# A change to a kernel

A Trainium2 kernel in raw Bass. Each change is traced through the code before it is run; then its result is given, and at the end why.

## The inputs

From the reference program:

~~~python
kernel_name = 'mk_adaln_d1_jaxref_r2_1c199f'
~~~

The reference program's inputs, by name, type and shape:

~~~text
L0_attn_x: float32 [1, 8192, 512]
L0_attn_Wq: float32 [1024, 512]
L0_attn_Wk: float32 [1024, 512]
L0_attn_Wv: float32 [1024, 512]
L0_attn_Wo: float32 [512, 1024]
L0_attn_Wg: float32 [1024, 512]
L0_attn_Wog: float32 [1024, 512]
L0_attn_Wd: float32 [16, 512]
L0_attn_bd: float32 [16]
L0_attn_norm_w: float32 [1024]
L0_ffn_W_r: float32 [512, 512]
L0_ffn_W_k: float32 [512, 512]
L0_ffn_W_v: float32 [512, 512]
L0_ffn_mu_r: float32 [512]
L0_ffn_mu_k: float32 [512]
L0_c: float32 [1, 512]
L0_wmod: float32 [512, 3072]
~~~

## The kernel

This version passes the check below. Parts that the changes do not touch are left out, as marked.

~~~python
from contextlib import ExitStack
import concourse.bass as bass
from concourse import mybir
F32 = mybir.dt.float32
F32R = mybir.dt.float32r
ALU = mybir.AluOpType
ACT = mybir.ActivationFunctionType
P = 128
DM = 512
HID = 1024
H = 16
DH = HID // H
TOK = 8192
CH = 128
NC = 2
T = NC * CH
NT = TOK // T
KD = DM // P
NP = HID // P
LN_EPS = 1e-5
RMS_EPS = 1.1920928955078125e-07
SA, CA, GA, SB, CB, GB = range(6)
def hold(eng, sem, value):
    if isinstance(value, int) and value <= 0:
        return
    eng.wait_ge(sem, value)
def signals(nc, ctx, prefix, names):
    return {n: ctx.enter_context(nc.semaphore(f"{prefix}_{n}")) for n in names.split()}
# ... lines 29 to 32 left out
def norm_parts(nc, ctx, name, sets):
    n = {"s": signals(nc, ctx, name, "x stats mv var_eps rstd xn")}
    for part, shape in (("x", [P, NC, DM]), ("stats", [P, sets, NC, 6]), ("mv", [P, sets, NC, 2]),
                        ("var_eps", [P, sets, NC]), ("rstd", [P, sets, NC])):
        n[part] = ctx.enter_context(nc.sbuf_tensor(f"{name}_norm_{part}", shape, F32))
    return n
def prepare(nc, t, jobs, name, norm=None, x_first=None, first=None):
    NS, NB = 4, 4
    is_mod = [len(job) == 2 for job in jobs]
    scales = [not m and job[1] is not None for m, job in zip(is_mod, jobs)]
    before = lambda flags, n: sum(flags[:n])
    banks_before = lambda n: 4 * (n - before(is_mod, n))
# ... lines 45 to 55 stand in the diff
            NV = 2 * KD + NP
            wd_rows = ctx.enter_context(nc.sbuf_tensor("wd_rows", [H, DM], F32))
            vec_rows = ctx.enter_context(nc.sbuf_tensor("vec_rows", [NV, P], F32))
            c_col = ctx.enter_context(nc.sbuf_tensor("c_col", [P, KD], F32))
            silu = ctx.enter_context(nc.sbuf_tensor("silu", [P, 3, KD], F32))
            wd_ps = ctx.enter_context(nc.psum_tensor("wd_ps", [P, 512], F32))
        block = ctx.enter_context(nc.Block())
        @block.sync
        def _(sp):
            for n, job in enumerate(jobs):
                if n >= NS:
                    m = n - NS
                    if scales[m]:
                        sp.wait_ge(s["scaled"], before(scales, m + 1))
                    else:
                        sp.wait_ge(s["read"], m + 1)
                sp.dma_start(stage[n % NS][:, :, :], job[0]).then_inc(loaded[n % NS], 16)
                if n == 1 and norm:
                    sp.dma_start(norm["x"][:, :, :], x_first).then_inc(norm["s"]["x"], 16)
                if n == 0 and first:
                    sp.dma_start(c_col[:, :], first["c"].rearrange("a (p t) -> (a p) t", t=KD)).then_inc(s["small"], 16)
                    sp.dma_start(wd_rows[:, :], first["wd"]).then_inc(s["small"], 16)
                    for vec, r0, rows in (("mu_r", 0, KD), ("mu_k", KD, KD), ("norm_w", 2 * KD, NP)):
                        sp.dma_start(vec_rows[r0:r0 + rows, :],
# ... lines 80 to 82 left out
        def _(pe):
            if first:
                pe.wait_ge(s["masks"], 1)
            for n, job in enumerate(jobs):
                if is_mod[n]:
                    m = before(is_mod, n)
                    pe.wait_ge(s["sum"], KD * (m + 1))
                    hold(pe, s["mod_out"], m - 1)
                    for b in range(KD):
                        last = nc.tensor.matmul(mod_ps[m % 2][:, b:b + 1], sums[:, m % 2, b * P:(b + 1) * P],
                                                t["ones"][:, 0:1], start=True, stop=True)
                    last.then_inc(s["read"], 1)
                    continue
                if scales[n]:
                    pe.wait_ge(s["scaled"], before(scales, n + 1))
                else:
                    pe.wait_ge(loaded[n % NS], 16 * (n // NS + 1))
                src = scaled if scales[n] else stage[n % NS]
                for k in range(4):
                    m = banks_before(n) + k
                    hold(pe, s["lo"], m - NB + 1)
# ... lines 104 to 106 left out
                    if k < 3:
                        last.then_inc(s["turned"], 1)
                last.then_inc(s["read"], 1)
# ... lines 110 to 116 left out
        def bank_ready(eng, n, k):
            if k < 3:
                eng.wait_ge(s["turned"], 3 * (n - before(is_mod, n)) + k + 1)
            else:
                eng.wait_ge(s["read"], n + 1)
        @block.gpsimd
        def _(pool):
            if first:
                pool.wait_ge(s["filled"], 1)
                one = t["ones"][:, :]
                nc.gpsimd.affine_select(out=t["ident"][:, :], in_=one, compare_op=ALU.is_equal, fill=0.0, base=0,
                                        pattern=[[-1, P]], channel_multiplier=1)
                nc.gpsimd.affine_select(out=t["upto"][:, :], in_=one, compare_op=ALU.is_ge, fill=0.0, base=0,
                                        pattern=[[1, P]], channel_multiplier=-1)
                nc.gpsimd.affine_select(out=t["after"][:, :], in_=one, compare_op=ALU.is_gt, fill=0.0, base=0,
                                        pattern=[[-1, P]], channel_multiplier=1).then_inc(s["masks"], 1)
            if norm:
                pool.wait_ge(norm["s"]["var_eps"], 1)
                nc.gpsimd.tensor_tensor(norm["rstd"][:, 0, :], norm["var_eps"][:, 0, :], t["minus_half"][:, 0:NC],
# ... lines 136 to 143 stand in the diff
                        pool.wait_ge(s["read"], earlier[-1] + 1)
                    for r in range(4):
                        last = nc.gpsimd.tensor_scalar(scaled[:, r, :], stage[n % NS][:, r, :], job[1][:, r:r + 1],
                                                       1.0, ALU.mult, ALU.mult)
                    last.then_inc(s["scaled"], 1)
        @block.scalar
        def _(act):
# ... lines 151 to 154 left out
            for n, job in enumerate(jobs):
                if is_mod[n]:
                    continue
                for k, (hi, _, col_scale) in enumerate(job[2]):
                    m = banks_before(n) + k
                    bank_ready(act, n, k)
                    if col_scale is None:
                        nc.scalar.copy(hi, bank[m % NB][:, :]).then_inc(s["hi"], 1)
                    else:
                        nc.scalar.activation(hi, bank[m % NB][:, :], ACT.Copy, scale=col_scale).then_inc(s["hi"], 1)
        @block.vector
        def _(dve):
            if first:
                nc.vector.memset(t["half"][:, :], 0.5)
                nc.vector.memset(t["ones"][:, :], 1.0).then_inc(s["filled"], 1)
                nc.vector.memset(t["minus_half"][:, :], -0.5)
                nc.vector.memset(t["zeros"][:, :], 0.0)
                dve.wait_ge(s["exp"], 1)
                nc.vector.tensor_scalar(silu[:, 1, :], silu[:, 0, :], 1.0, None, ALU.add).then_inc(s["one"], 1)
                dve.wait_ge(s["one"], 1)
                nc.vector.reciprocal(silu[:, 2, :], silu[:, 1, :]).then_inc(s["one"], 1)
                dve.wait_ge(s["one"], 2)
# ... lines 177 to 200 stand in the diff
                    dve.wait_ge(norm["s"]["x"], 16)
                    for c in range(NC):
                        last = nc.vector.bn_stats(norm["stats"][:, 0, c, :], norm["x"][:, c, :])
                    last.then_inc(norm["s"]["stats"], 1)
                    dve.wait_ge(norm["s"]["stats"], 1)
                    for c in range(NC):
                        last = nc.vector.bn_aggr(norm["mv"][:, 0, c, :], norm["stats"][:, 0, c, :])
                    last.then_inc(norm["s"]["mv"], 1)
                    dve.wait_ge(norm["s"]["mv"], 1)
                    nc.vector.tensor_scalar(norm["var_eps"][:, 0, :], norm["mv"][:, 0, :, 1], LN_EPS, None,
                                            ALU.add).then_inc(norm["s"]["var_eps"], 1)
                if n == 4 and norm:
                    dve.wait_ge(norm["s"]["rstd"], 1)
                    for c in range(NC):
                        nc.vector.tensor_scalar(norm["x"][:, c, :], norm["x"][:, c, :], norm["mv"][:, 0, c, 0:1],
                                                norm["rstd"][:, 0, c:c + 1], ALU.subtract,
                                                ALU.mult).then_inc(norm["s"]["xn"], 1)
                if is_mod[n]:
                    m = before(is_mod, n)
                    dve.wait_ge(loaded[n % NS], 16 * (n // NS + 1))
                    for k in range(KD):
                        rows, weight = stage[n % NS][:, k, :], t["silu_c"][:, k:k + 1]
                        if k == 0:
                            if first:
                                dve.wait_ge(s["silu"], 1)
                            nc.vector.tensor_scalar(sums[:, m % 2, :], rows, weight, None, ALU.mult).then_inc(s["sum"], 1)
                        else:
                            dve.wait_ge(s["sum"], KD * m + k)
                            nc.vector.scalar_tensor_tensor(out=sums[:, m % 2, :], in0=rows, scalar=weight, in1=sums[:, m % 2, :],
                                                           op0=ALU.mult, op1=ALU.add).then_inc(s["sum"], 1)
                    if unfinished is not None:
                        finish_mod(unfinished)
                    unfinished = n
                    continue
                if unfinished is not None:
                    finish_mod(unfinished)
                    unfinished = None
                for k, (hi, lo, col_scale) in enumerate(job[2]):
                    m = banks_before(n) + k
                    dve.wait_ge(s["hi"], m + 1)
                    if col_scale is None:
                        nc.vector.tensor_tensor(lo, bank[m % NB][:, :], hi.bitcast(F32),
                                                ALU.subtract).then_inc(s["lo"], 1)
                    else:
                        nc.vector.scalar_tensor_tensor(out=lo, in0=bank[m % NB][:, :], scalar=col_scale,
                                                       in1=hi.bitcast(F32), op0=ALU.mult,
                                                       op1=ALU.subtract).then_inc(s["lo"], 1)
                if n == 1 and first:
# ... lines 249 to 254 left out
                    nc.vector.tensor_copy(t["mu"][:, :, :],
                                          vecs[:, 0:2 * KD].rearrange("p (m k) -> p m k", m=2)).then_inc(s["mu"], 1)
                    nc.vector.tensor_copy(t["norm_w"][:, :], vecs[:, 2 * KD:])
                    dve.wait_ge(s["mu"], 1)
                    nc.vector.tensor_scalar(t["one_minus_mu"][:, :, :], t["mu"][:, :, :], -1.0, 1.0, ALU.mult, ALU.add)
KINDS = "gqk"
VZ = (512 + H) // 2
USES = [(kind, b) for b in range(4) for kind in KINDS] + [("v", b) for b in range(4)]
# ... lines 263 to 269 stand in the diff
        def ps(name, shape):
            return ctx.enter_context(nc.psum_tensor(name, shape, F32))
        x = norm["x"]
        hT = sb("hT", [P, KD, T])
        h_hi = sb("h_hi", [P, KD, T], F32R)
        h_lo = sb("h_lo", [P, KD, T], F32R)
        q = sb("q", [P, NP, T])
        kg = sb("kg", [P, NP, T])
        v = sb("v", [P, NC, HID])
        o = sb("o", [P, 2, NC, CH])
        prob = sb("prob", [P, 2, 4, CH])
# ... lines 281 to 283 left out
        state = sb("state", [P, NP, DH])
        held = sb("held", [P, 2, DH])
        mid = sb("mid", [P, 2, DH])
        kw = sb("kw", [P, NC, P])
        qg = sb("qg", [P, 2, T])
        grown = sb("grown", [P, 2, T])
        gate = sb("gate", [P, 2, T])
        stats, mv, var_eps, rstd = (norm[part][:, 0] for part in ("stats", "mv", "var_eps", "rstd"))
        zt = sb("zt", [P, 3, NC, H])
        cum_out = sb("cum_out", [2 * NC * H, CH])
        w_new = sb("w_new", [P, 4, NC * H])
# ... lines 295 to 300 stand in the diff
        psO, psN = psP[:, :, 0, :], psP[0:2 * NC * H, 0, 1, :]
# ... lines 302 to 309 stand in the diff
        grow = [ctx.enter_context(nc.semaphore(f"a_grow{n}")) for n in range(2)]
        block = ctx.enter_context(nc.Block())
        def evacuated(eng, i, u):
            if u < 0:
                i, u = i - 1, u + NU
                if isinstance(i, int) and i < 0:
                    return
            kind, b = USES[u]
            if kind == "k":
                hold(eng, s["k"], NP * i + b + 1)
            else:
                hold(eng, s["by_act"], NA * i + BY_ACT.index(USES[u]) + 1)
# ... lines 322 to 324 left out
            return NA * i + BY_ACT.index(use) + 1
        def spread_rows(sp, i, p):
            hold(sp, s["e"], NP * i + p - 3)
            sp.dma_start(cum_rows[:, p % 4, :, :].rearrange("p (h c) t -> p h (c t)", h=2),
                         cum_b[i, 0, 2 * p:2 * p + 2, :].unsqueeze(0).to_broadcast([P, 2, T])
                         ).then_inc(spread[p % 4], 16)
        def grow_rows(sp, i, p):
            hold(sp, s["qg"], NP * i + p - 1)
# ... lines 333 to 344 stand in the diff
                if gla and p + 4 < NP:
                    spread_rows(sp, j, p + 4)
                if gla and p + 2 < NP:
                    grow_rows(sp, j, p + 2)
                if p == 7 and proj:
                    sp.wait_ge(s["n_rows"], 16 * (i + 1))
                    for pair in range(4):
                        spread_rows(sp, i, pair)
                    for pair in range(2):
                        grow_rows(sp, i, pair)
                if gla and (p > 0 or not opens):
                    store_o(sp, j if p else j - 1, (p - 1) % NP)
                if p == 6 and proj:
                    sp.wait_ge(s["n_out"], i + 1)
                    sp.dma_start(cum_v[i], cum_out[:, :]).then_inc(s["n_rows"], 16)
                if p == 0 and proj:
                    sp.wait_ge(s["h_lo"], KD * (i + 1))
                    for part, h in enumerate((h_hi, h_lo)):
                        sp.dma_start(h_v[i, :, part, :, :], h[:, :, :].bitcast(F32)).then_inc(s["h_kept"], 16)
        @block.sync
# ... lines 365 to 370 stand in the diff
                sp_tile(sp, i, True, True, 2)
            sp_tile(sp, NT - 2, True, True, 1)
            sp_tile(sp, NT - 1, True, True, 0)
            sp_tile(sp, NT, True, False, 0)
            store_o(sp, NT - 1, NP - 1)
            for n in range(2):
                sp.wait_ge(store[n], 16 * NP // 2 * NT)
            sp.wait_ge(s["h_kept"], 32 * NT)
        def project(i, kind, b, pe, turns_decay=False):
# ... lines 380 to 382 left out
            for k in range(KD):
                if u == 0:
                    pe.wait_ge(s["h_lo"], KD * i + k + 1)
                if kind == "v":
                    c, at, n = (b // 2, b % 2 * VZ, VZ) if b < 4 else (b - 4, 0, 512)
                    hh, hl = (a[:, k, c * CH:(c + 1) * CH] for a in (h_hi, h_lo))
                    wh, wl = (a[:, k, at:at + n] for a in W["v0" if b < 4 else "v1"])
                    last = three_passes(nc, bank[:, 0:n], hh, hl, wh, wl, k == 0, k == KD - 1)
                else:
                    wh, wl = (a[:, k, b * P:(b + 1) * P] for a in W[kind])
# ... lines 393 to 396 left out
            last.then_inc(s["proj"], 1)
# ... lines 398 to 406 left out
        def weigh_v(pe, n, p):
            pe.wait_ge(s["prob"], n + 1)
            pe.wait_ge(s["mid"], n + 1)
            pe.wait_ge(s["held"], n + 1)
            pe.wait_ge(s["qg"], n + 1)
            hold(pe, s["o"], n)
            for c in range(NC):
                for h in range(2):
                    side = (h + c) % 2
                    nc.tensor.matmul(psO[side * DH:(side + 1) * DH, h, :], v[:, c, p * P + h * DH:p * P + (h + 1) * DH],
                                     prob[:, p % 2, 2 * h + c, :], start=True, stop=False, tile_position=(0, side * DH))
        def add_held(pe, p):
            for c, s_in in enumerate((held, mid)):
                for h in range(2):
                    r, side = slice(h * DH, (h + 1) * DH), (h + c) % 2
                    last = nc.tensor.matmul(psO[side * DH:(side + 1) * DH, h, :], s_in[r, p % 2, :],
# ... lines 423 to 432 stand in the diff
                    pe.wait_ge(s["k"], n + 1)
                    hold(pe, s["prob"], n)
                    for c in range(NC):
                        last = nc.tensor.transpose(psX[:, c, :], kg[:, p, c * CH:(c + 1) * CH], t["ident"][:, :])
                    last.then_inc(s["kT"], 1)
                if p == 6 and proj:
                    pe.wait_ge(s["g_raw"], i + 1)
                    pe.wait_ge(s["hT"], KD * (i + 2 if prep else i + 1))
                    for n3, m in enumerate(("upto", "after", "ones")):
# ... lines 442 to 444 left out
                if p == 0 and gla:
                    project(j, "v", 4, pe)
                if p > 0 and proj:
                    project(i, "g", p - 1, pe)
                if gla:
                    if p > 0 or not opens:
                        if p == 7 and proj:
                            pe.wait_ge(s["n_out"], i + 1)
                        weigh_v(pe, n - 1, (p - 1) % NP)
                    pe.wait_ge(s["kw"], n + 1)
                    hold(pe, s["state"], n)
                    pe.wait_ge(s["by_act"], act_done(j, ("q", p)))
                    pe.wait_ge(s["by_act"], act_done(j, ("v", 5 if p > 3 else 3)))
                    for c in range(NC):
                        for h in range(2):
                            r = slice(h * DH, (h + 1) * DH)
                            last = nc.tensor.matmul(psK[r, c, :], kw[:, c, r],
                                                    v[:, c, p * P + h * DH:p * P + (h + 1) * DH],
                                                    start=True, stop=True, tile_position=(0, h * DH))
                    last.then_inc(s["inc"], 1)
                    for c in range(NC):
                        for b in range(2):
                            for h in range(2):
                                r, rows = slice(h * DH, (h + 1) * DH), slice(b * DH, (b + 1) * DH)
                                last = nc.tensor.matmul(psS[rows, h, c, :], kg[r, p, c * CH + b * DH:c * CH + (b + 1) * DH],
                                                        q[r, p, c * CH:(c + 1) * CH], start=True, stop=True,
                                                        tile_position=(h * DH, b * DH))
                    last.then_inc(s["score"], 1)
                    if p > 0 or not opens:
                        add_held(pe, (p - 1) % NP)
                if p == 0 and gla:
                    project(j, "v", 5, pe)
                if p > 0 and proj:
                    project(i, "q", p - 1, pe)
                    if p == 6:
                        pe.wait_ge(s["w_new"], i + 1)
                        if gla:
                            hold(pe, s["o"], n)
                    project(i, "k", p - 1, pe, p == 6)
                if p == 4 and proj:
                    for b in range(4):
                        project(i, "v", b, pe)
            if proj:
# ... lines 488 to 501 left out
        def affine_h(act, n):
            hold(act, s["h_lo"], KD * n)
            for k in range(KD):
                act.wait_ge(s["xT"], KD * n + 2 * (k // 2) + 2)
                nc.scalar.activation(hT[:, k, :], psT[:, k, :], ACT.Identity, bias=t["mod"][:, SA, k:k + 1],
                                     scale=t["ca1"][:, k:k + 1]).then_inc(s["hT"], 1)
        def round_h(act, i):
            act.wait_ge(s["hT"], KD * (i + 1))
            hold(act, s["proj"], NU * i)
# ... lines 511 to 513 left out
        def copy_v(act, i, b):
            bank = psJ[USES.index(("v", b)) % 2]
            act.wait_ge(s["proj"], proj_done(i, ("v", b)))
            hold(act, s["gla"], NP * (i - 1) + (4 if b < 4 else 8))
# ... lines 518 to 524 left out
            last.then_inc(s["by_act"], 1)
        def copy_g(act, i, b):
            act.wait_ge(s["proj"], proj_done(i, ("g", b)))
            hold(act, s["k"], NP * i + b - 1)
            nc.scalar.activation(gate[:, b % 2, :], psJ[USES.index(("g", b)) % 2][:, 0:T], ACT.Tanh,
                                 scale=0.5).then_inc(s["by_act"], 1)
# ... lines 531 to 535 left out
        def copy_q(act, i, b):
            act.wait_ge(s["proj"], proj_done(i, ("q", b)))
            hold(act, s["score"], NP * (i - 1) + b + 1)
            hold(act, s["qg"], NP * (i - 1) + b + 1)
            nc.scalar.copy(q[:, b, :], psJ[USES.index(("q", b)) % 2][:, 0:T]).then_inc(s["by_act"], 1)
        def turn_decay(act, i):
            act.wait_ge(s["cum"], i + 1)
            hold(act, s["cur"], i)
# ... lines 544 to 546 left out
        def keep_state(act, j, p):
            n = NP * j + p
            hold(act, s["state"], n + 1 - NP)
            hold(act, s["gla"], n - 1)
            nc.scalar.copy(held[:, p % 2, :], state[:, p, :]).then_inc(s["held"], 1)
        def copy_o(act, n, p, j):
            act.wait_ge(s["gla"], n + 1)
            hold(act, store[p % 2], 16 * (NP // 2 * j + p // 2))
            nc.scalar.copy(o[:, p % 2, :, :], psO[:, :, :]).then_inc(s["o"], 1)
        def act_tile(act, i, gla, proj, prep, opens=False):
            j = i - 1
            for p in range(NP):
                n = NP * j + p
                if gla:
                    act.wait_ge(s["mask"], n + 1)
                    hold(act, s["gla"], n - 1)
                    if p == 0:
                        act.wait_ge(s["cur"], i)
                    for c in range(NC):
                        for h in range(2):
                            last = nc.scalar.activation(prob[:, p % 2, 2 * h + c, :], cum_rows[:, p % 4, 2 * h + c, :], ACT.Exp,
# ... lines 568 to 570 left out
                    if p == 6 and proj:
# ... lines 572 to 574 left out
                if p > 0 and proj:
# ... lines 576 to 578 left out
                if gla and (p > 0 or not opens):
                    copy_o(act, n - 1, (p - 1) % NP, j if p else j - 1)
                if p == 0 and gla:
                    copy_v(act, j, 4)
                if p == 0 and proj:
                    round_h(act, i)
                if p > 0 and proj:
                    copy_q(act, i, p - 1)
                if p == 4 and proj:
                    for b in range(4):
                        copy_v(act, i, b)
                if p == 6 and proj and not gla:
                    turn_decay(act, i)
                if p == (2 if gla else 5) and prep:
                    affine_h(act, i + 1)
            if proj:
# ... lines 595 to 597 left out
        def _(act):
            affine_h(act, 0)
            act.wait_ge(s["zero"], 1)
# ... lines 601 to 608 left out
        def norm_stats(dve, n):
# ... lines 610 to 619 left out
            nc.vector.tensor_scalar(var_eps[:, :], mv[:, :, 1], LN_EPS, None, ALU.add).then_inc(s["var_eps"], 1)
        def norm_x(dve, n):
            dve.wait_ge(s["rstd"], n + 1)
            for c in range(NC):
                nc.vector.tensor_scalar(x[:, c, :], x[:, c, :], mv[:, c, 0:1], rstd[:, c:c + 1], ALU.subtract,
                                        ALU.mult).then_inc(s["xn"], 1)
# ... lines 626 to 629 left out
        def gate_k(dve, i, b):
            dve.wait_ge(s["by_act"], act_done(i, ("g", b)))
            dve.wait_ge(s["proj"], proj_done(i, ("k", b)))
            hold(dve, s["score"], NP * (i - 1) + b + 1)
            nc.vector.scalar_tensor_tensor(out=kg[:, b, :], in0=gate[:, b % 2, :], scalar=1.0,
                                           in1=psJ[USES.index(("k", b)) % 2][:, 0:T], op0=ALU.add,
                                           op1=ALU.mult).then_inc(s["k"], 1)
        def grow_q(dve, j, p):
            n = NP * j + p
            dve.wait_ge(s["by_act"], act_done(j, ("q", p)))
            dve.wait_ge(grow[p % 2], 16 * (NP // 2 * j + p // 2 + 1))
# ... lines 641 to 650 stand in the diff
                                            t["bd"][:, :].unsqueeze(1).to_broadcast([P, NC, H]),
                                            ALU.add).then_inc(s["zb"], 1)
                    dve.wait_ge(s["zb"], i + 1)
                    nc.vector.scalar_tensor_tensor(out=zt[:, 2, :, :], in0=zt[:, 1, :, :], scalar=-1.0,
                                                   in1=zt[:, 1, :, :], op0=ALU.mult, op1=ALU.min).then_inc(s["softin"], 1)
                if gla:
                    if p == 0:
                        dve.wait_ge(s["cur"], i)
                    dve.wait_ge(s["kT"], n + 1)
                    hold(dve, s["inc"], n)
                    nc.vector.tensor_tensor(
                        kw[:, :, :].rearrange("p c (h d) -> p c h d", h=2),
                        psX.rearrange("p c (h d) -> p c h d", h=2),
                        w_cur[:, 2, :, 2 * p:2 * p + 2].unsqueeze(3).to_broadcast([P, NC, 2, DH]),
                        ALU.mult).then_inc(s["kw"], 1)
                    grow_q(dve, j, p)
                    dve.wait_ge(s["score"], n + 1)
                    dve.wait_ge(s["held"], n + 1)
                    nc.vector.scalar_tensor_tensor(out=mid[:, p % 2, :], in0=state[:, p, :], scalar=w_all[:, 0, p:p + 1],
                                                   in1=psK[:, 0, :], op0=ALU.mult, op1=ALU.add).then_inc(s["mid"], 1)
                    dve.wait_ge(s["mid"], n + 1)
                    nc.vector.scalar_tensor_tensor(out=state[:, p, :], in0=mid[:, p % 2, :], scalar=w_all[:, 1, p:p + 1],
                                                   in1=psK[:, 1, :], op0=ALU.mult, op1=ALU.add).then_inc(s["state"], 1)
                    dve.wait_ge(s["e"], n + 1)
                    nc.vector.tensor_tensor(prob[:, p % 2, :, :].rearrange("p (h c) t -> p h c t", h=2),
                                            prob[:, p % 2, :, :].rearrange("p (h c) t -> p h c t", h=2), psS, ALU.mult).then_inc(s["prob"], 1)
                if p == 0 and proj:
                    for k in range(KD):
                        rest_h(dve, i, k)
                if p == 5 and proj:
                    dve.wait_ge(s["l"], i + 1)
                    nc.vector.scalar_tensor_tensor(out=zt[:, 0, :, :], in0=zt[:, 1, :, :], scalar=0.0, in1=zt[:, 2, :, :],
                                                   op0=ALU.max, op1=ALU.add).then_inc(s["soft"], 1)
                    dve.wait_ge(s["soft"], i + 1)
                    nc.vector.tensor_scalar(g_raw[:, :].rearrange("p (h c) -> p c h", c=NC), zt[:, 0, :, :], -1.0, None,
                                            ALU.mult).then_inc(s["g_raw"], 1)
                if p == 6 and proj:
# ... lines 688 to 690 left out
                if p == 0 and not gla:
# ... lines 692 to 697 left out
                if p > 0 and proj:
                    gate_k(dve, i, p - 1)
            if proj:
                dve.wait_ge(s["w_new"], i + 1)
                hold(dve, s["state"], NP * i)
# ... lines 703 to 706 left out
                nc.vector.tensor_copy(w_cur[:, :, :, :], w_new[:, 0:3, :].rearrange("p a (h c) -> p a c h", c=NC)).then_inc(s["cur"], 1)
                gate_k(dve, i, NP - 1)
        @block.vector
        def _(dve):
            nc.vector.memset(state[:, :, :], 0.0).then_inc(s["zero"], 1)
            dve.wait_ge(s["zero"], 1)
# ... lines 713 to 722 left out
        def mask_rows(pool, i, p, fill):
            pool.wait_ge(spread[p % 4], 16 * (NP // 4 * i + p // 4 + 1))
            hold(pool, s["mask"], NP * i + p)
            nc.gpsimd.tensor_tensor(tick[:, 1:2], t["zeros"][:, :], t["zeros"][:, :], ALU.mult)
            nc.gpsimd.affine_select(out=cum_rows[:, p % 4, :, :], in_=cum_rows[:, p % 4, :, :], compare_op=ALU.is_ge,
                                    fill=fill, base=0, pattern=[[0, 4], [1, CH]],
                                    channel_multiplier=-1).then_inc(s["mask"], 1)
        def pool_tile(pool, i, gla, proj, prep, fill):
            j = i - 1
            for p in range(NP):
                if gla:
                    mask_rows(pool, j, p, fill)
                if p == 0 and not gla:
# ... lines 736 to 748 left out
def output_pass(nc, t, W, x_v, o_v, h_v, out_v):
    with ExitStack() as ctx:
        def sb(name, shape, dt=F32):
            return ctx.enter_context(nc.sbuf_tensor(name, shape, dt))
        def ps(name, shape):
            return ctx.enter_context(nc.psum_tensor(name, shape, F32))
# ... lines 755 to 759 left out
        og = sb("og", [P, 2, 2, T])
# ... lines 761 to 787 left out
        s = signals(nc, ctx, "b", "xb ol hl og sg sq sum4 sum2 sum1 ss ve3 rstd3 z zh zl wo x1 "
                 "st2 mv2 ve2 rstd2 xn2 xT2 h2 prev mixr xr_hi xr prevk mixk xk_hi xk last rr rs kt relu k2 ka_hi ka "
                 "kv fin1 fin keep store zero")
        block = ctx.enter_context(nc.Block())
        def load_h(sp, i):
            for part, h in enumerate((h_hi, h_lo)):
                sp.dma_start(h[:, :, :].bitcast(F32), h_v[i, :, part, :, :]).then_inc(s["hl"], 16)
        def load_o(sp, i):
            for h in range(2):
                for side in range(2):
                    c = (h + side) % 2
                    sp.dma_start(o[h * DH:(h + 1) * DH, :, c * CH:(c + 1) * CH],
                                 o_v[i, side * DH:(side + 1) * DH, :, h, :]).then_inc(s["ol"], 16)
        def sp_tile(sp, i, att, ffn, prep):
            j = i - 1
            if att:
                hold(sp, s["keep"], i)
                sp.dma_start(x1[:, :, :], x_v[i]).then_inc(s["xb"], 16)
            if prep:
                sp.wait_ge(s["og"], 4 * (i + 1))
# ... lines 808 to 845 left out
        def pe_tile(pe, i, att, ffn, prep, behind=False):
# ... lines 847 to 849 left out
            if att:
                pe.wait_ge(s["hl"], 32 * (i + 1))
                for n in range(4):
# ... lines 853 to 856 left out
                    for b in range(2 * n, 2 * n + 2):
                        for k in range(KD):
                            wh, wl = (a[:, k, b * P:(b + 1) * P] for a in W["og"])
                            last = three_passes(nc, psG[n % 2][:, b % 2 * T:(b % 2 + 1) * T], wh, wl, h_hi[:, k, :],
                                                h_lo[:, k, :], k == 0, k == KD - 1)
                    last.then_inc(s["og"], 1)
            if ffn and behind:
                turn_x2(pe, j)
            if att:
                pe.wait_ge(s["sum1"], i + 1)
                hold(pe, s["fin1"], NC * j)
                for c in range(NC):
                    last = nc.tensor.matmul(psR[0][:, c:c + 1], sq[:, 0, c * CH:(c + 1) * CH], t["ones"][:, 0:1],
# ... lines 870 to 872 left out
                for c in range(NC):
                    ready = [(2 * n, pe, s["zl"], 4 * i + n + 1) for n in range(4)]
                    rows_product(psW[c], z_hi, z_lo, W["o"], c, 0, NP, ready if c == 0 else ()).then_inc(s["wo"], 1)
            if ffn:
# ... lines 877 to 880 left out
                for c in range(NC):
                    rows_product(psR[c], ra_hi, ra_lo, W["r"], c, 0, KD).then_inc(s["rr"], 1)
            if ffn:
# ... lines 884 to 886 left out
                for n in range(KD):
                    for k in range(KD):
                        wh, wl = (a[:, k, n * P:(n + 1) * P] for a in W["k2"])
# ... lines 890 to 893 left out
                for c in range(NC):
                    ready = [(k, pe, s["ka"], KD * j + k + 1) for k in range(KD)]
                    rows_product(psR[c], ra_hi, ra_lo, W["v2"], c, 0, KD, ready if c == 0 else ()).then_inc(s["kv"], 1)
# ... lines 897 to 904 left out
        def act_tile(act, i, att, ffn, prep):
# ... lines 906 to 909 left out
            if att:
# ... lines 911 to 915 left out
                for n in range(4):
                    act.wait_ge(s["og"], 4 * i + n + 1)
                    hold(act, s["z"], 4 * i + n - 1)
                    nc.scalar.activation(og[:, n % 2, :, :], psG[n % 2][:, :].rearrange("p (b t) -> p b t", b=2),
# ... lines 920 to 925 left out
            if ffn:
                hold(act, s["last"], j + 1)
                for k in range(KD):
                    act.wait_ge(s["xT2"], KD * j + 2 * (k // 2) + 2)
                    nc.scalar.activation(h2[:, k, 1:T + 1], psT[:, k, :], ACT.Identity, bias=t["mod"][:, SB, k:k + 1],
                                         scale=t["cb1"][:, k:k + 1]).then_inc(s["h2"], 1)
# ... lines 932 to 936 left out
            if ffn:
                for n in range(KD):
# ... lines 939 to 942 left out
                    nc.scalar.activation(relu[:, n % 2, 1, :], relu[:, n % 2, 0, :], ACT.Square).then_inc(s["k2"], 1)
        @block.scalar
        def _(act):
            act.wait_ge(s["zero"], 1)
# ... lines 947 to 952 left out
        def row_stats(dve, n):
# ... lines 954 to 962 left out
            nc.vector.tensor_scalar(var_eps[:, 0, :], mv[:, :, 1], LN_EPS, None, ALU.add).then_inc(s["ve2"], 1)
        def norm_second(dve, n):
            dve.wait_ge(s["rstd2"], n + 1)
            hold(dve, s["xT2"], KD * n)
            for c in range(NC):
                nc.vector.tensor_scalar(x2n[:, c, :], x1[:, c, :], mv[:, c, 0:1], rstd[:, 0, c:c + 1],
                                        ALU.subtract, ALU.mult).then_inc(s["xn2"], 1)
        def shift_mix(dve, j, m, hi, lo, s_prev, s_mix, s_hi, s_lo):
            for k in range(KD):
                last = nc.vector.tensor_scalar(prev[:, k, :], h2[:, k, 0:T], t["one_minus_mu"][:, m, k:k + 1], None,
                                               ALU.mult)
            last.then_inc(s_prev, 1)
            dve.wait_ge(s_prev, j + 1)
            for k in range(KD):
                last = nc.vector.scalar_tensor_tensor(out=mix[:, k, :], in0=h2[:, k, 1:T + 1],
                                                      scalar=t["mu"][:, m, k:k + 1], in1=prev[:, k, :],
                                                      op0=ALU.mult, op1=ALU.add)
            last.then_inc(s_mix, 1)
            dve.wait_ge(s_mix, j + 1)
            nc.vector.tensor_copy(hi[:, :, :], mix[:, :, :]).then_inc(s_hi, 1)
            dve.wait_ge(s_hi, j + 1)
            nc.vector.tensor_tensor(lo[:, :, :], mix[:, :, :], hi[:, :, :].bitcast(F32), ALU.subtract).then_inc(s_lo, 1)
# ... lines 985 to 988 left out
        def dve_tile(dve, i, att, ffn, prep):
            j = i - 1
            if att:
                dve.wait_ge(s["sq"], 2 * (i + 1))
                for n in range(4):
                    cols = o[:, 2 * n:2 * n + 2, :]
                    dve.wait_ge(s["sg"], 4 * i + n + 1)
                    nc.vector.tensor_tensor(cols, cols, og[:, n % 2, :, :], ALU.mult).then_inc(s["z"], 1)
# ... lines 997 to 1000 left out
                nc.vector.tensor_scalar(var_eps[:, 1, :], psR[0][:, 0:NC], 1.0 / HID, RMS_EPS, ALU.mult,
                                        ALU.add).then_inc(s["ve3"], 1)
# ... lines 1003 to 1010 left out
                nc.vector.tensor_copy(h2[:, :, 0:1], h2[:, :, T:T + 1]).then_inc(s["last"], 1)
            if att:
                dve.wait_ge(s["rstd3"], i + 1)
                dve.wait_ge(s["xb"], 16 * (i + 1))
                for c in range(NC):
                    dve.wait_ge(s["wo"], NC * i + c + 1)
                    nc.vector.scalar_tensor_tensor(out=x1[:, c, :], in0=psW[c][:, :], scalar=rstd[:, 1, c:c + 1],
                                                   in1=x1[:, c, :], op0=ALU.mult, op1=ALU.add).then_inc(s["x1"], 1)
                dve.wait_ge(s["x1"], NC * (i + 1))
                row_stats(dve, i)
            if ffn:
                dve.wait_ge(s["rr"], NC * (j + 1))
                for n in range(KD):
                    dve.wait_ge(s["k2"], KD * j + n + 1)
# ... lines 1025 to 1030 left out
            if ffn:
                for c in range(NC):
                    dve.wait_ge(s["kv"], NC * j + c + 1)
                    nc.vector.tensor_tensor(r[:, c, :], psR[c][:, :], r[:, c, :], ALU.mult).then_inc(s["fin1"], 1)
                    dve.wait_ge(s["fin1"], NC * j + c + 1)
                    nc.vector.tensor_tensor(r[:, c, :], x1_old[:, c, :], r[:, c, :], ALU.add).then_inc(s["fin"], 1)
# ... lines 1037 to 1040 left out
        def _(dve):
            nc.vector.memset(h2[:, :, 0:1], 0.0).then_inc(s["zero"], 1)
            dve.wait_ge(s["zero"], 1)
# ... lines 1044 to 1054 left out
        def pool_tile(pool, i, att, ffn, prep):
            if att:
                pool.wait_ge(s["sq"], 2 * (i + 1))
                nc.gpsimd.tensor_tensor(sq[:, 0:4, :], sq[:, 0:4, :], sq[:, 4:8, :], ALU.add).then_inc(s["sum4"], 1)
                pool.wait_ge(s["sum4"], i + 1)
                nc.gpsimd.tensor_tensor(sq[:, 0:2, :], sq[:, 0:2, :], sq[:, 2:4, :], ALU.add).then_inc(s["sum2"], 1)
                pool.wait_ge(s["sum2"], i + 1)
                nc.gpsimd.tensor_tensor(sq[:, 0, :], sq[:, 0, :], sq[:, 1, :], ALU.add).then_inc(s["sum1"], 1)
# ... lines 1063 to 1071 left out
def adaln_gla_block(nc, x, wq, wk, wv, wo, wg, wog, wd, bd, norm_w, w_r, w_k, w_v, mu_r, mu_k, c, wmod, out):
    o_dram = nc.dram_tensor("o_dram", (NT, P, NP, T), F32).ap()
    x_v = x.rearrange("a (i c p) d -> (a i) p c d", c=NC, p=CH)
    out_v = out.rearrange("a (i c p) d -> (a i) p c d", c=NC, p=CH)
    cum_dram = nc.dram_tensor("cum_dram", (NT, 2 * NC * H, CH), F32).ap()
    cum_v = cum_dram
    cum_b = cum_dram.rearrange("i (a h c) t -> i a h (c t)", a=2, c=NC)
    h_dram = nc.dram_tensor("h_dram", (NT, P, 2, KD * T), F32).ap()
    h_v = h_dram.rearrange("i p a (k t) -> i p a k t", k=KD)
    o_v = o_dram.rearrange("i p b (c t) -> i p b c t", c=NC)
    with ExitStack() as ctx:
        t = {}
        for name, shape, dt in (
            ("ones", [P, P], F32), ("ident", [P, P], F32), ("upto", [P, P], F32), ("after", [P, P], F32),
            ("zeros", [P, 1], F32), ("minus_half", [P, 4], F32), ("bd", [P, H], F32),
            ("mu", [P, 2, KD], F32), ("one_minus_mu", [P, 2, KD], F32), ("norm_w", [P, NP], F32),
            ("silu_c", [P, KD], F32), ("mod", [P, 6, KD], F32), ("ca1", [P, KD], F32), ("cb1", [P, KD], F32),
            ("ga", [P, KD], F32), ("gb", [P, KD], F32),
            ("half", [P, 1], F32),
        ):
            t[name] = ctx.enter_context(nc.sbuf_tensor(f"c_{name}", shape, dt))
        small = {"c": c, "wd": wd, "bd": bd, "mu_r": mu_r, "mu_k": mu_k, "norm_w": norm_w}
        wmod_v = wmod.rearrange("(p t) (v n) -> v p t n", t=KD, v=6)
        def pair(ctx2, name, blocks, width):
            return [ctx2.enter_context(nc.sbuf_tensor(f"w_{name}_{part}", [P, blocks, width], F32R))
                    for part in ("hi", "lo")]
        def rows(w, n):
            return w.rearrange("(n r p) d -> n p r d", r=4, p=P)[n]
        with ExitStack() as first:
            W = {name: pair(first, name, KD, HID) for name in "qgk"}
            W["v0"] = pair(first, "v0", KD, 512 + H)
            norm = norm_parts(nc, first, "an", 1)
            first.enter_context(nc.sbuf_tensor("a_filler", [P, 8], F32))
            W["v1"] = pair(first, "v1", KD, 512)
            t["wd_hi"], t["wd_lo"] = (a[:, :, 512:512 + H] for a in W["v0"])
            jobs = []
            for name, w in (("q", wq), ("g", wg), ("k", wk), ("v", wv)):
                for n in range(2):
                    half = t["half"][:, 0:1] if name == "k" else None
                    into, at = (W[f"v{n}"], 0) if name == "v" else (W[name], n * 512)
                    cols = [(*(a[:, k, at:at + 512] for a in into), half) for k in range(KD)]
                    jobs.append((rows(w, n), None, cols))
# ... lines 1114 to 1120 stand in the diff
                W[name] = pair(second, name, KD, DM)
            cols = {name: [(*(a[:, k, :] for a in W[name]), None) for k in range(KD)] for name in ("r", "k2", "v2")}
            og, o = [], []
            for n in range(2):
                og.append((rows(wog, n), None, [(*(a[:, k, n * 512:(n + 1) * 512] for a in W["og"]), None)
                                                for k in range(KD)]))
# ... lines 1127 to 1135 stand in the diff
        "L0_attn_bd", "L0_attn_norm_w", "L0_ffn_W_r", "L0_ffn_W_k", "L0_ffn_W_v", "L0_ffn_mu_r", "L0_ffn_mu_k", "L0_c",
        "L0_wmod"]
def kernel(**inputs):
    import numpy as _np
    import concourse.bacc as _bacc
    from concourse import mybir as _mybir
    from concourse.bass_utils import run_bass_kernel_spmd as _run
# ... lines 1143 to 1152 left out
~~~

## The check

Each version is built for the chip and then run in the instruction-level simulator with its race detector on. The run must end, and the outputs must be finite and agree with the reference within bounds. A version can fail by a data race, a semaphore race, a deadlock, NaN or inf, wrong values, a read of memory that it has not written, or a refusal by the build. The simulator fills memory that was never written with NaN and refuses most reads of bytes that still belong to an earlier tile.

## Change 1, to the kernel above

~~~diff
--- before.py
+++ after.py
@@ -45,11 +45,10 @@
     with ExitStack() as ctx:
         stage = [ctx.enter_context(nc.sbuf_tensor(f"{name}_stage{n}", [P, 4, 512], F32)) for n in range(NS)]
         scaled = ctx.enter_context(nc.sbuf_tensor(f"{name}_scaled", [P, 4, 512], F32))
-        sign = ctx.enter_context(nc.sbuf_tensor(f"{name}_sign", [P, 4, KD], F32))
         sums = ctx.enter_context(nc.sbuf_tensor(f"{name}_sums", [P, 2, 512], F32))
         bank = [ctx.enter_context(nc.psum_tensor(f"{name}_ps{n}", [P, 512], F32)) for n in range(NB)]
         mod_ps = [ctx.enter_context(nc.psum_tensor(f"{name}_mod{n}", [P, 512], F32)) for n in range(2)]
-        s = signals(nc, ctx, name, "turned hi lo scaled read sum mod_out gate step "
+        s = signals(nc, ctx, name, "turned hi lo scaled read sum mod_out "
                     "small filled masks exp one silu wd wd_hi mu")
         loaded = [ctx.enter_context(nc.semaphore(f"{name}_loaded{n}")) for n in range(NS)]
         if first:
@@ -136,8 +135,6 @@
                                         ALU.pow).then_inc(norm["s"]["rstd"], 1)
             for n, job in enumerate(jobs):
                 if scales[n]:
-                    if before(scales, n) == 0:
-                        pool.wait_ge(s["gate"], sum(1 for m, q in zip(is_mod, jobs) if m and q[1] in (GA, GB)))
                     pool.wait_ge(loaded[n % NS], 16 * (n // NS + 1))
                     earlier = [m for m in range(n) if scales[m]]
                     if earlier:
@@ -177,24 +174,11 @@
                 nc.vector.tensor_tensor(t["silu_c"][:, :], c_col[:, :], silu[:, 2, :], ALU.mult).then_inc(s["silu"], 1)
             def finish_mod(n):
                 v, m = jobs[n][1], before(is_mod, n)
-                gates = sum(1 for mod, job in zip(is_mod[:n], jobs) if mod and job[1] in (GA, GB))
                 dve.wait_ge(s["read"], n + 1)
                 nc.vector.tensor_copy(t["mod"][:, v, :], mod_ps[m % 2][:, 0:KD]).then_inc(s["mod_out"], 1)
                 dve.wait_ge(s["mod_out"], m + 1)
-                g = t["mod"][:, v, :]
-                if v in (CA, CB):
-                    nc.vector.tensor_scalar(t["ca1" if v == CA else "cb1"][:, :], g, 1.0, None, ALU.add)
-                if v in (GA, GB):
-                    nc.vector.tensor_scalar(sign[:, 0, :], g, 0.0, 2.0, ALU.is_ge, ALU.mult)
-                    nc.vector.scalar_tensor_tensor(out=sign[:, 1, :], in0=g, scalar=-1.0, in1=g, op0=ALU.mult,
-                                                   op1=ALU.max).then_inc(s["step"], 1)
-                    dve.wait_ge(s["step"], 2 * gates + 1)
-                    nc.vector.tensor_scalar(sign[:, 2, :], sign[:, 1, :], 0.25, None, ALU.max)
-                    nc.vector.tensor_scalar(sign[:, 3, :], sign[:, 0, :], -1.0, None, ALU.add).then_inc(s["step"], 1)
-                    dve.wait_ge(s["step"], 2 * gates + 2)
-                    nc.vector.tensor_tensor(t["ga" if v == GA else "gb"][:, :], sign[:, 2, :], sign[:, 3, :],
-                                            ALU.mult).then_inc(s["gate"], 1)
-                    dve.wait_ge(s["gate"], gates + 1)
+                if v == CA:
+                    nc.vector.tensor_scalar(t["ca1"][:, :], t["mod"][:, v, :], 1.0, None, ALU.add)
             unfinished = None
             for n, job in enumerate(jobs):
                 if n == 2 and norm:
@@ -263,7 +247,8 @@
 USES += [(kind, b) for b in range(4, NP) for kind in KINDS] + [("v", 4), ("v", 5)]
 BY_ACT = [u for u in USES if u[0] != "k"]
 NU, NA = len(USES), len(BY_ACT)
-def attention_pass(nc, t, W, norm, x_v, o_v, h_v, cum_v, cum_b):
+MODS = (GA, GB, SB, CB)
+def attention_pass(nc, t, W, norm, wmod_v, x_v, o_v, h_v, cum_v, cum_b):
     with ExitStack() as ctx:
         def sb(name, shape, dt=F32):
             return ctx.enter_context(nc.sbuf_tensor(name, shape, dt))
@@ -295,6 +280,9 @@
         w_cur = sb("w_cur", [P, 3, NC, H])
         w_all = sb("w_all", [P, NC, NP])
         tick = sb("tick", [P, 2])
+        m_rows = sb("m_rows", [P, KD, 512])
+        m_sums = sb("m_sums", [P, 512])
+        sign = sb("sign", [P, 4, KD])
         psB = ps("psB", [P, 2, 4, CH])
         psS, psX, psK = psB[:, :, 0:2, :], psB[:, 0, 2:4, :], psB[:, 1, 2:4, 0:DH]
         psP = ps("psP", [P, 2, 4, CH])
@@ -302,8 +290,9 @@
         psJ = [ps(f"psJ{n}", [P, 512]) for n in range(2)]
         psT = ps("psT", [P, KD, T])
         psC = psT[:, 1, NC * H:4 * NC * H]
+        psM = psP[:, 1, 2, 0:KD]
         s = signals(nc, ctx, "a", "xT hT h_hi h_lo h_kept zb softin e1 l soft g_raw cum w_new n_turned n_out n_rows "
-                 "cur proj by_act k e mask score prob kT kw inc mid state held qg gla o zero")
+                 "m_rows m_sum m_read m_out gate cur proj by_act k e mask score prob kT kw inc mid state held qg gla o zero")
         s.update(norm["s"])
         store = [ctx.enter_context(nc.semaphore(f"a_store{n}")) for n in range(2)]
         spread = [ctx.enter_context(nc.semaphore(f"a_spread{n}")) for n in range(4)]
@@ -333,12 +322,18 @@
             sp.dma_start(grown[:, p % 2, :],
                          cum_b[i, 1, 2 * p:2 * p + 2, :].unsqueeze(1).to_broadcast([2, DH, T])
                          ).then_inc(grow[p % 2], 16)
+        def load_mod(sp, m):
+            hold(sp, s["m_sum"], KD * m)
+            sp.dma_start(m_rows[:, :, :], wmod_v[MODS[m]]).then_inc(s["m_rows"], 16)
         def store_o(sp, j, p):
             sp.wait_ge(s["o"], NP * j + p + 1)
             sp.dma_start(o_v[j, :, p, :, :], o[:, p % 2, :, :]).then_inc(store[p % 2], 16)
         def sp_tile(sp, i, gla, proj, prep, opens=False):
             j = i - 1
             for p in range(NP):
+                if p == 1 and not gla:
+                    for m in range(1, len(MODS)):
+                        load_mod(sp, m)
                 if p == 1 and prep > 1:
                     sp.wait_ge(s["xT"], KD * (i + 2))
                     sp.dma_start(x[:, :, :], x_v[i + 2]).then_inc(s["x"], 16)
@@ -365,6 +360,7 @@
         def _(sp):
             sp.wait_ge(s["xT"], KD)
             sp.dma_start(x[:, :, :], x_v[1]).then_inc(s["x"], 16)
+            load_mod(sp, 0)
             sp_tile(sp, 0, False, True, 2)
             sp_tile(sp, 1, True, True, 2, True)
             with sp.Fori(2, NT - 2) as i:
@@ -423,10 +419,19 @@
                                             qg[r, p % 2, c * CH:(c + 1) * CH], start=False, stop=True,
                                             tile_position=(h * DH, side * DH))
             last.then_inc(s["gla"], 1)
+        def finish_mod(pe, m):
+            pe.wait_ge(s["m_sum"], KD * (m + 1))
+            hold(pe, s["m_out"], m)
+            for b in range(KD):
+                last = nc.tensor.matmul(psM[:, b:b + 1], m_sums[:, b * P:(b + 1) * P], t["ones"][:, 0:1],
+                                        start=True, stop=True)
+            last.then_inc(s["m_read"], 1)
         def pe_tile(pe, i, gla, proj, prep, opens=False):
             j = i - 1
             for p in range(NP):
                 n = NP * j + p
+                if not gla and 1 < p <= len(MODS) + 1:
+                    finish_mod(pe, p - 2)
                 if p == (1 if gla else 4) and prep:
                     turn_x(pe, i + 1)
                 if gla:
@@ -641,10 +646,43 @@
             hold(dve, s["gla"], n - 1)
             nc.vector.tensor_tensor(qg[:, p % 2, :], q[:, p, :], grown[:, p % 2, :],
                                     ALU.mult).then_inc(s["qg"], 1)
+        def weigh_mod(dve, m):
+            dve.wait_ge(s["m_rows"], 16 * (m + 1))
+            hold(dve, s["m_read"], m)
+            for k in range(KD):
+                rows, weight = m_rows[:, k, :], t["silu_c"][:, k:k + 1]
+                if k == 0:
+                    nc.vector.tensor_scalar(m_sums[:, :], rows, weight, None, ALU.mult).then_inc(s["m_sum"], 1)
+                else:
+                    dve.wait_ge(s["m_sum"], KD * m + k)
+                    nc.vector.scalar_tensor_tensor(out=m_sums[:, :], in0=rows, scalar=weight, in1=m_sums[:, :],
+                                                   op0=ALU.mult, op1=ALU.add).then_inc(s["m_sum"], 1)
+        def keep_mod(dve, m):
+            v, g = MODS[m], t["mod"][:, MODS[m], :]
+            dve.wait_ge(s["m_read"], m + 1)
+            nc.vector.tensor_copy(g, psM).then_inc(s["m_out"], 1)
+            dve.wait_ge(s["m_out"], m + 1)
+            if v == CB:
+                nc.vector.tensor_scalar(t["cb1"][:, :], g, 1.0, None, ALU.add)
+            if v in (GA, GB):
+                nc.vector.tensor_scalar(sign[:, 0, :], g, 0.0, 2.0, ALU.is_ge, ALU.mult)
+                nc.vector.scalar_tensor_tensor(out=sign[:, 1, :], in0=g, scalar=-1.0, in1=g, op0=ALU.mult,
+                                               op1=ALU.max).then_inc(s["gate"], 1)
+                dve.wait_ge(s["gate"], 3 * m + 1)
+                nc.vector.tensor_scalar(sign[:, 2, :], sign[:, 1, :], 0.25, None, ALU.max)
+                nc.vector.tensor_scalar(sign[:, 3, :], sign[:, 0, :], -1.0, None, ALU.add).then_inc(s["gate"], 1)
+                dve.wait_ge(s["gate"], 3 * m + 2)
+                nc.vector.tensor_tensor(t["ga" if v == GA else "gb"][:, :], sign[:, 2, :], sign[:, 3, :],
+                                        ALU.mult).then_inc(s["gate"], 1)
+                dve.wait_ge(s["gate"], 3 * m + 3)
         def dve_tile(dve, i, gla, proj, prep, opens=False):
             j = i - 1
             for p in range(NP):
                 n = NP * j + p
+                if not gla and 1 < p <= len(MODS) + 1:
+                    keep_mod(dve, p - 2)
+                if not gla and 0 < p <= len(MODS):
+                    weigh_mod(dve, p - 1)
                 if p == 5 and proj:
                     dve.wait_ge(s["by_act"], act_done(i, ("v", 3)))
                     nc.vector.tensor_tensor(zt[:, 1, :, :], zt[:, 0, :, :],
@@ -1114,7 +1152,7 @@
                 if name == "g":
                     jobs += [(wmod_v[v], v) for v in (SA, CA)]
             prepare(nc, t, jobs, "p", norm, x_v[0], small)
-            attention_pass(nc, t, W, norm, x_v, o_v, h_v, cum_v, cum_b)
+            attention_pass(nc, t, W, norm, wmod_v, x_v, o_v, h_v, cum_v, cum_b)
         with ExitStack() as second:
             W = {"og": pair(second, "og", KD, HID), "o": pair(second, "o", NP, DM)}
             for name in ("r", "k2", "v2"):
@@ -1127,9 +1165,8 @@
                 o.append((wo.rearrange("(r p) (n d) -> n p r d", p=P, n=2)[n], t["ga"],
                           [(*(a[:, 4 * n + k, :] for a in W["o"]), t["norm_w"][:, 4 * n + k:4 * n + k + 1])
                            for k in range(4)]))
-            mod = {v: (wmod_v[v], v) for v in (GA, GB, SB, CB)}
-            jobs = [mod[GA], mod[GB], og[0], o[0], og[1], o[1], mod[SB], mod[CB],
-                    (rows(w_v, 0), t["gb"], cols["v2"]), (rows(w_r, 0), None, cols["r"]), (rows(w_k, 0), None, cols["k2"])]
+            jobs = [og[0], o[0], og[1], o[1], (rows(w_v, 0), t["gb"], cols["v2"]), (rows(w_r, 0), None, cols["r"]),
+                    (rows(w_k, 0), None, cols["k2"])]
             prepare(nc, t, jobs, "s")
             output_pass(nc, t, W, x_v, o_v, h_v, out_v)
 _INS = ["L0_attn_x", "L0_attn_Wq", "L0_attn_Wk", "L0_attn_Wv", "L0_attn_Wo", "L0_attn_Wg", "L0_attn_Wog", "L0_attn_Wd",
~~~

### Trace

1. The hunks in order.
- `prepare`: drops `sign`, the `gate` and `step` semaphores, Pool's `gate` wait, and the GA/GB/CB arithmetic of `finish_mod`.
- Module level: adds `MODS = (GA, GB, SB, CB)`; `attention_pass` gains `wmod_v`.
- SBUF: adds `m_rows` [P,4,512], `m_sums` [P,512], `sign` [P,4,4].
- PSUM: `psM = psP[:, 1, 2, 0:KD]`. Semaphores: `m_rows m_sum m_read m_out gate`.
- SP: `load_mod(0)` before tile 0, then 1 to 3 at p=1 of tile 0.
- PE: `finish_mod(p-2)` at p=2..5. DVE: `keep_mod(p-2)` at p=2..5, `weigh_mod(p-1)` at p=1..4.
- The second `prepare` loses its four mod jobs.

2. Does the first `prepare` still make all it must? Its mods are SA and CA. `v == CA` writes `ca1`, after the wait on `mod_out`. `silu_c` is written there under `s["silu"]`. `ca1` is used only in the next Block, as `affine_h` already used it, and the new uses of `silu_c` are there too.

3. The second `prepare` has seven jobs, all non-mod: og0, o0, og1, o1, v2, r, k2. Its scaled jobs are n=1, 3, 4. The removed Pool wait protected `t["ga"]` and `t["gb"]`; these are now written by `keep_mod(0)` and `keep_mod(1)` in the attention Block, which ends first. Stage reuse on SP: n=4 has m=0, unscaled, so `read` >= 1; n=5 has m=1, scaled, so `scaled` >= 1; n=6 has m=2, so `read` >= 3. PE waits for `loaded[n % NS]` or `scaled`. For n=3 Pool also waits for `read` >= 2, and for n=4 `read` >= 4. With `is_mod` all false, `banks_before(n)` is 4n and `turned` counts 3n+k+1. Consistent. `cb1`, written by `keep_mod(3)`, is read only in `output_pass`.

4. Handshake of `m_rows`. `load_mod(m)` holds `m_sum` >= 4m. Load 1 issues at `m_sum` 4, when all four reads of slot 0 are complete; load 3 at 12. DVE waits for 16(m+1): 16, 32, 48, 64. Could two loads share one count in flight? No: `m_sum` 4m follows DVE's wait for 16m, so the earlier DMA has delivered its whole increment. This meets the Trainium skill's DMA page, which warns against in-flight DMAs sharing a semaphore.

5. `m_sums`: k=0 of mod m waits for `m_read` >= m, so PE has finished reading the old sums. Steps k=1..3 wait for `m_sum` 4m+k, covering the same-engine read-after-write. PE waits for 4(m+1). For m=3 the waits are 13, 14, 15 and PE's 16.

6. `psM`: PE holds `m_out` >= m before rewriting, and DVE waits for `m_read` >= m+1. `psP` is 2*4*128*4 = 4096 B, two banks. `psM` sits in the second at columns 256..259. Does `start=True` there destroy another accumulation? The other printed users of that bank are `psO[:, 1, :]`, filled by `weigh_v` and `add_held`, which first run in tile 1. `psN` is in the first bank. Four `start=True` matmuls clear bits, not data, so earlier columns keep their sums. The first `weigh_v` waits for `prob` >= 1, incremented by DVE in tile 1, after `keep_mod(3)` and its `m_out` wait. No bank conflict remains. Lines 398 to 406 and 488 to 501 are left out; use of that bank there cannot be checked.

7. Can tile 0 deadlock? SP p=0 waits for `h_lo` 4, from DVE p=0. DVE p=1 needs load 0, issued before `sp_tile`. PE p=2 needs `m_sum` 4 from DVE p=1. DVE p=2 needs `m_read` 1 from the top of PE p=2, then load 1, which needs only `m_sum` 4.

8. The projections share `psJ`. At PE p=3, `q2` needs `k1` evacuated; `gate_k(0,1)` is at the end of DVE p=2, whose new work needs only PE's p=2 top. At PE p=4, `v1` (use 13) needs use 11, `k3`, from the end of DVE p=4. DVE p=4 needs `m_read` 3, posted at PE's p=4 top, and load 3, which needs `m_sum` 12 from DVE p=3. PE p=5 top needs `m_sum` 16 from DVE p=4; DVE p=5 needs `m_read` 4 from there. No cycle.

9. SP loads `x_v[2]` only after the three mod loads. Its own wait is `xT` >= 8, which `turn_x(pe, 1)` at PE p=4 supplies, so the last load (needing DVE p=3) is no later dependency. `x_v[1]` was issued before `load_mod(0)`. The hidden DVE lines 692 to 697 cannot be judged further.

10. `keep_mod` gates: m=0 waits for 1, 2, 3 and m=1 for 4, 5, 6, matching three increments each. `sign[:, 0]` and `sign[:, 2]` carry no increment, but the following instruction's increment does; the DVE queue is strict FIFO in the skill's account. GB's rewrite of `sign` follows the wait for 3. `tensor_copy` reads one fp32 PSUM input, which is legal. Writing `t["mod"]` rows GA to CB does not touch row SA read by ACT.

11. Does `not gla` occur again? Only tile 0 has it, as in `sp_tile(sp, 0, False, True, 2)`; tile NT passes gla True. So each new block runs once.

12. Space per partition. q, g, k pairs 98304; v0 16896; v1 16384; norm 4176; filler 32; constants 2408. Subtotal 138200. Attention before the change: hT, h_hi, h_lo 12288; q, kg, v 24576; o 2048; prob 4096; state 2048; held and mid 1024; kw 1024; qg, grown, gate 6144; zt 384; cum_out 512; w_new 512; w_cur 384; w_all 64; tick 8. That is 55112. From hidden lines 281 to 283, `cum_rows` by its indexing is 4*4*128*4 = 8192, and `g_raw` 128. New: 8192 + 2048 + 64 = 10304. Total 138200 + 55112 + 8320 + 10304 = 211936, against about 212,800 B. The rest is about 900 B. Rounding small tensors to 32 B would take about 256 B, leaving about 600. One more hidden tensor of a few hundred bytes fits; one of 1 KiB would not. No printed name demands one that large.

13. Values: `m_rows` takes `wmod_v[v]` as [P,4,512], the shape `stage` took, and the sums use the same order and operands. No value changes.

14. Weighing: no printed race, stall or value fault. The riskiest new access is `psM` in the `psO` bank, closed by `hold(pe, s["m_out"], m)` and by `pe.wait_ge(s["prob"], n + 1)`. The remaining doubt is the narrow SBUF margin with hidden allocations. The forecast is a pass, with a build refusal for space as the leading alternative.

Verdict before the run: it passes the check (chance of passing: 83 in 100).

### Result

The version passed the check. It also gave the right result on a Trainium2 chip.

## Why change 1 passed

A near version deadlocked:

~~~text
DeadlockException: Deadlock detected!
simulate(): machine quiescent with 8 timeline(s) still parked — deadlock:
  Core 0: DVE waits for SP, SP waits for PE, PE waits for DVE.
  The program has branches, so an instruction said to be still to come may never run.
  Core 0: DVE is stuck at I-5587 (EventSemaphore, just before kernel.py:654): a_m_rows (Sem142) is 16 and must be >= 32. SP I-483 (DMACopy, kernel.py:327) would add 16, but comes 1 instruction after I-481, where SP is stuck; 2 more instructions would add to it.
[cut]
~~~

From that version to this one:

~~~diff
--- before.py
+++ after.py
@@ -332,9 +332,10 @@
             j = i - 1
             for p in range(NP):
+                if p == 1 and not gla:
+                    for m in range(1, len(MODS)):
+                        load_mod(sp, m)
                 if p == 1 and prep > 1:
                     sp.wait_ge(s["xT"], KD * (i + 2))
                     sp.dma_start(x[:, :, :], x_v[i + 2]).then_inc(s["x"], 16)
-                if not gla and 1 < p <= len(MODS):
-                    load_mod(sp, p - 1)
                 if gla and p + 4 < NP:
                     spread_rows(sp, j, p + 4)
~~~

SP runs its queue in order, and in tile 0 its wait for the x load at `p == 1` decides what can be issued after it. The x load needs `sp.wait_ge(s["xT"], KD * (i + 2))`, so `xT` >= 8, and PE supplies that only through `turn_x(pe, i + 1)` at its p=4. PE reaches p=4 only past `finish_mod(pe, 1)` at p=3, which waits for `m_sum` >= 8. DVE makes those sums in `weigh_mod(dve, 1)` at p=2, after `m_rows` >= 32, which needs `load_mod(sp, 1)`.

The passing version issues loads 1 to 3 before the `xT` wait. They need only `m_sum` 4, 8 and 12, which DVE reaches at p=1, 2 and 3 without PE's p=4.

The near version put `load_mod(sp, p - 1)` after the x load, from p=2. Its message fits: DVE is stuck with `a_m_rows` at 16, needing 32; SP I-483, a `load_mod` DMA, lies behind I-481, where SP waits for PE. That is the `xT` wait, since SP's other waits between load 0 and load 1, on `h_lo` and `m_sum`, are on DVE's counts. PE in turn waits for DVE. The message does not name PE's wait; it is likely the one on `m_sum` >= 8.

The rule comes from the code and the message: a load that PE's progress depends on must not stand on SP behind a wait for later PE work.

The trace in hindsight. The forecast was right. Step 9 decided it: it placed `load_mod` ahead of the `xT` >= 8 wait and named `turn_x(pe, 1)` at PE p=4 as the supplier, with steps 7 and 8 closing the DVE and PE waits. It did not spell out that the reverse order closes a cycle through `finish_mod(pe, 1)`. The counts in steps 3, 4, 8 and 10 recount as written, and so does step 12: 211936 of about 212,800 bytes, about 900 left. Step 12 took `cum_rows` and `g_raw` from their indexing, and steps 6 and 9 left hidden lines open. The pass settles the space doubt, and shows no conflict in the `psM` bank and no stall from the unseen DVE lines. The chip run also gave the right result.

To carry over. When new loads join an in-order DMA queue, check each wait ahead of them: if its supplier is another engine's later step, confirm that this engine can get there without the new loads.
